# A change to a kernel

A Trainium2 kernel in raw Bass. Each change is traced through the code before it is run; then its result is given, and at the end why.

## The inputs

From the reference program:

~~~python
kernel_name = 'mk_adj_preln_d2_adj_r2_09d77f'
~~~

The reference program's inputs, by name, type and shape:

~~~text
x: float32 [32, 256, 128]
adj: float32 [256, 256]
L0_gnn_W: float32 [128, 128]
L0_gnn_a: float32 [256, 1]
L1_gnn_Wg0: float32 [128, 128]
L1_gnn_bg0: float32 [128]
L1_gnn_Wg1: float32 [128, 128]
L1_gnn_bg1: float32 [128]
L1_gnn_Wih: float32 [4, 512, 128]
L1_gnn_Whh: float32 [4, 512, 128]
L1_gnn_bih: float32 [4, 512]
L1_gnn_bhh: float32 [4, 512]
~~~

## The kernel

This version passes the check below. Parts that the changes do not touch are left out, as marked.

~~~python
import concourse.bass as bass
from concourse import mybir
from contextlib import ExitStack
def preln_gat_gcn_lstm_kernel(
    nc: bass.Bass,
    x: bass.AP,
    adj: bass.AP,
    adj_t: bass.AP,
    w_gat: bass.AP,
    w_gat_t: bass.AP,
    a_gat: bass.AP,
    w_gcn0: bass.AP,
# ... lines 13 to 20 left out
):
# ... lines 22 to 24 left out
    ACT = mybir.ActivationFunctionType
    B, N, D = x.shape
    P = 128
    assert D == P and N == 2 * P
    TILES = B * N // P
    PAIRS = B // 2
    NODES = B * N
    QUARTER = TILES // 4
    PN = 2 * N
    EPS = 1e-5
# ... lines 35 to 40 stand in the diff
    out_v = out.rearrange("b (u p) f -> p (b u) f", p=P)
    ctx = ExitStack()
    with ctx:
        def sb(name, shape, dt=fp32):
            return ctx.enter_context(nc.sbuf_tensor(name, shape, dt))
# ... lines 46 to 59 stand in the diff
        wext = sb("wext", [P, D + 1])
        wa2 = sb("wa2", [P, P])
        wt = sb("wt", [P, D])
        a12 = sb("a12", [P, 2])
# ... lines 64 to 97 stand in the diff
        psT = ps[:, 0, :]
        psW = ps[:, 1:3, 0:2 * (D + 1)]
        psS = ps[:, 3, :]
        psPT = ps[:, 4:6, :]
        psA = ps[:, 6:8, 0:2 * (D + 2)]
        x_in = [sem(f"x_in{c}") for c in range(4)]
        gat_w_in = sem("gat_w_in")
        adj_in = sem("adj_in")
        gcn_w_in = sem("gcn_w_in")
# ... lines 107 to 114 stand in the diff
        stats_ok = sem("stats_ok")
        ln_ok = sem("ln_ok")
        dve_step = sem("dve_step")
        a_y = sem("a_y")
        a_T = sem("a_T")
        a_hT = sem("a_hT")
        a_W = sem("a_W")
        a_S = sem("a_S")
        a_wh = sem("a_wh")
        a_t = sem("a_t")
        a_bias = sem("a_bias")
# ... lines 126 to 157 stand in the diff
                body(0)
# ... lines 159 to 170 stand in the diff
                    eng.wait_ge(s, n)
            else:
                eng.wait_ge(s, n)
        LSTM = [(1, 2), (2, 4), (3, 4), (4, 8)]
        def lstm_shape(p, nb):
            return N // p, nb * (N // p), B // (2 * nb)
        def gates_of(p):
            return GATES * p - 1
        gate_base, act_base, h_base = {}, {}, {}
        g0 = a0 = h0 = 0
# ... lines 181 to 186 left out
        h_total = h0
# ... lines 188 to 203 left out
        def _(sp):
# ... lines 205 to 210 left out
            with sp.Fori(0, PAIRS) as q:
                sp.wait_ge(d_out, q + 1)
                sp.dma_start(out_v[:, bass.ds(q * 4, 4), :], xs[:, bass.ds(q * 4, 4), :]).then_inc(stored, 16)
            sp.wait_ge(stored, 16 * PAIRS)
        @block.gpsimd
        def _(pool):
            n = 0
            def done(ins):
                nonlocal n
# ... lines 220 to 328 stand in the diff
                                    after(act, c_h[par], h_n, 0)
                                nc.scalar.activation(lw[:, par, g, 0:cols], ps[:, 4 * par + g, 0:cols],
# ... lines 331 to 339 stand in the diff
            n = 0
            def done(ins):
                nonlocal n
# ... lines 343 to 415 stand in the diff
                    nc.vector.reciprocal(rinv[:, :].rearrange("p (b u) -> p b u", b=2),
# ... lines 417 to 448 stand in the diff
                        ins = nc.vector.scalar_tensor_tensor(dst, ps[:, s, :], 0.0, hi.bitcast(fp32), ALU.max,
# ... lines 450 to 460 stand in the diff
                per = sum(2 * ((1 if k == 0 else 3) - 1 + 2) for k in range(p))
                def one(it):
                    s_n = 0
                    for k in range(p):
                        for par in range(2):
                            a_n = it * (gates_of(p) + p) + (act_base[p] + (0 if k == 0 else 4 + 5 * (k - 1)))
                            row = lambda r: lw[:, par, r, 0:cols]
                            def own(ins):
                                nonlocal s_n
                                s_n += 1
                                ins.then_inc(dve_step, 1)
                                dve.wait_ge(dve_step, it * per + (steps + s_n))
                            dve.wait_ge(c_act[par], a_n + 2)
                            if k == 0:
                                nc.vector.tensor_tensor(row(R_C), row(I), row(G), ALU.mult).then_inc(c_cell[par], 1)
                                dve.wait_ge(c_act[par], a_n + 4)
                            else:
                                own(nc.vector.tensor_tensor(row(R_IG), row(I), row(G), ALU.mult))
                                dve.wait_ge(c_act[par], a_n + 3)
                                own(nc.vector.tensor_tensor(row(R_C), row(F), row(R_C), ALU.mult))
                                nc.vector.tensor_tensor(row(R_C), row(R_C), row(R_IG), ALU.add
                                                        ).then_inc(c_cell[par], 1)
                                dve.wait_ge(c_act[par], a_n + 5)
                            own(nc.vector.tensor_tensor(row(R_H), row(O), row(R_TC), ALU.mult))
                            if k == p - 1:
                                hi = window_cols(h_hi, p, nb, it * 2 + par, k)
                                lo = window_cols(h_lo, p, nb, it * 2 + par, k)
                                src = like_cols(lw[:, par, R_H, :], p, nb)
                            else:
                                hi, lo = s_hi[:, par, 0:cols], s_lo[:, par, 0:cols]
                                src = row(R_H)
                            own(nc.vector.tensor_copy(hi, src))
                            nc.vector.tensor_tensor(lo, src, hi.bitcast(fp32), ALU.subtract).then_inc(c_h[par], 1)
# ... lines 494 to 587 stand in the diff
                            for u in range(2):
                                c = slice((2 * b + u) * P, (2 * b + u + 1) * P)
# ... lines 590 to 600 stand in the diff
                nw, cols, its = lstm_shape(p, nb)
                def one(it):
                    for k in range(p):
                        for par in range(2):
                            chunk = it * 2 + par
                            gates = [I, G, O] if k == 0 else [I, G, F, O]
                            if k == 0 and par == 0 and idx > 0:
                                pp, pnb = LSTM[idx - 1]
# ... lines 609 to 615 stand in the diff
                            for g in gates:
                                ins = product(dst(g), w(0, g), v, True, k == 0)
                                if k == 0:
                                    ins.then_inc(c_gate[par], 1)
                            if k > 0:
                                pe.wait_ge(c_h[par], it * p + (h_base[p] + k))
                                hv = (s_hi[:, par, 0:cols], s_lo[:, par, 0:cols])
                                for g in gates:
# ... lines 624 to 637 stand in the diff
    import concourse.bacc as bacc
    from concourse import mybir
    from concourse.bass_utils import run_bass_kernel_spmd
    x, adj, W = np.asarray(x), np.asarray(adj), np.asarray(L0_gnn_W)
    weight = lambda w: np.ascontiguousarray(np.asarray(w).transpose(2, 0, 1))
    bias = lambda b: np.ascontiguousarray(np.asarray(b).reshape(4, 4, 128).transpose(2, 0, 1))
    ins = {
        "x": x, "adj": adj, "adj_t": np.ascontiguousarray(adj.T), "w_gat": W, "w_gat_t": np.ascontiguousarray(W.T),
        "a_gat": np.ascontiguousarray(np.asarray(L0_gnn_a).reshape(2, 128).T), "w_gcn0": np.asarray(L1_gnn_Wg0), "b_gcn0": np.asarray(L1_gnn_bg0),
        "w_gcn1": np.asarray(L1_gnn_Wg1), "b_gcn1": np.asarray(L1_gnn_bg1), "w_ih_t": weight(L1_gnn_Wih),
# ... lines 648 to 658 left out
~~~

## The check

Each version is built for the chip and then run in the instruction-level simulator with its race detector on. The run must end, and the outputs must be finite and agree with the reference within bounds. A version can fail by a data race, a semaphore race, a deadlock, NaN or inf, wrong values, a read of memory that it has not written, or a refusal by the build. The simulator fills memory that was never written with NaN and refuses most reads of bytes that still belong to an earlier tile. The race detector takes semaphore waits and drains, with what follows from them, as order. Queue order serves between TensorE's matmuls and transposes, except in the row-tile case below; on another engine it does not order a compute instruction's write after an earlier compute instruction's read, whatever the distance. It also counts as data races, when nothing orders them, two engines on one PSUM bank and 32-partition quadrant, reads included; two matmuls from different row tiles of one tiling mode into one bank and quadrant; and two Pool instructions in which different Q7 cores both read or both write the same 16 partitions, the cores being counted from each operand's start partition. A wait on an engine's compute instruction covers its earlier compute instructions. Most reads of SBUF or PSUM bytes last written under another tensor's name are refused, padding included.

## Change 1, to the kernel above

~~~diff
--- before.py
+++ after.py
@@ -35,6 +35,7 @@
     SLOPE = 0.2
     MASKED = -1e30
     SKIPS = 4
+    GCN_LOADS = 10
     GATES = 4
     I, F, G, O = range(GATES)
     x_v = x.rearrange("b (u p) f -> p (b u) f", p=P)
@@ -46,14 +47,14 @@
         def sem(name):
             return ctx.enter_context(nc.semaphore(name))
         xs = sb("xs", [P, TILES, D])
-        h_hi = sb("h_hi", [P, NODES], fp32r)
-        h_lo = sb("h_lo", [P, NODES], fp32r)
         wl_hi = sb("wl_hi", [P, 2, SKIPS, GATES * D], fp32r)
         wl_lo = sb("wl_lo", [P, 2, SKIPS, GATES * D], fp32r)
         work = sb("work", [P, 8192])
         s_hi = sb("s_hi", [P, 4, 512], fp32r)
         s_lo = sb("s_lo", [P, 4, 512], fp32r)
-        wh = sb("wh", [P, 2, 4, D + 2])
+        v_norm = sb("v_norm", [P, 4, D])
+        adj_raw = sb("adj_raw", [P, 2, N])
+        adjT_raw = sb("adjT_raw", [P, 2, N])
         adj_neg = sb("adj_neg", [P, 2, N])
         adjT_hi = sb("adjT_hi", [P, 2, N], fp32r)
         adjT_lo = sb("adjT_lo", [P, 2, N], fp32r)
@@ -64,34 +65,43 @@
         wg_raw = sb("wg_raw", [P, 2, D])
         wg_hi = sb("wg_hi", [P, 2, D], fp32r)
         wg_lo = sb("wg_lo", [P, 2, D], fp32r)
-        brow = sb("brow", [64, 2, 512], fp32r)
-        ones64 = sb("ones64", [64, P], fp32r)
+        b_raw = sb("b_raw", [96, 2, D])
+        b_full = sb("b_full", [96, 2, D])
+        b0_parts = sb("b0_parts", [96, D], fp32r)
+        b1_parts = sb("b1_parts", [64, 4, D], fp32r)
+        rs_full = sb("rs_full", [P, N])
+        rs_parts = sb("rs_parts", [96, N], fp32r)
+        ones = sb("ones", [P, P], fp32r)
         ident = sb("ident", [P, P])
+        ident_r = sb("ident_r", [P, P], fp32r)
         bl_raw = sb("bl_raw", [P, 2, SKIPS * GATES])
         bl = sb("bl", [P, SKIPS * GATES])
         stats = sb("stats", [P, 2, TILES, 6])
-        mean = sb("mean", [P, 2, TILES])
-        rstd = sb("rstd", [P, 2, TILES])
+        shift = sb("shift", [P, 2, TILES])
+        scale = sb("scale", [P, 2, TILES])
         ln_a = sb("ln_a", [P, TILES])
         ln_b = sb("ln_b", [P, TILES])
         ln_c = sb("ln_c", [P, TILES])
         half = sb("half", [P, TILES])
-        m2 = sb("m2", [P, 2, 4])
+        m2 = sb("m2", [P, 3, 4])
         vtop = sb("vtop", [P, 4])
         vneg = sb("vneg", [P, 4])
         negm = sb("negm", [P, 4])
-        ebias = sb("ebias", [P, 2, 4, 2])
-        e_low = sb("e_low", [P, 4, N])
+        ebias = sb("ebias", [P, 3, 4, 2])
         rinv = sb("rinv", [P, 4])
+        with ExitStack() as early:
+            def sb_early(name, shape):
+                return early.enter_context(nc.sbuf_tensor(name, shape, fp32))
+            hT = sb_early("hT", [P, 512])
+            score = sb_early("score", [P, 3, 4, N])
+            e_one = sb_early("e_one", [P, 4, N])
+            e_low = sb_early("e_low", [P, 4, N])
+            prob = sb_early("prob", [P, 4, N])
+            pT = sb_early("pT", [P, 4, N])
+            wh = sb_early("wh", [P, 3, 4, D + 2])
+        h_hi = sb("h_hi", [P, NODES], fp32r)
+        h_lo = sb("h_lo", [P, NODES], fp32r)
         wraw = work[:, 0:4096].rearrange("p (w s g) -> p w s g", w=2, s=SKIPS)
-        tt = work[:, 4096:6144].rearrange("p (q k j) -> p q k j", q=2, k=4)
-        pT = work[:, 6144:7168].rearrange("p (k i) -> p k i", k=4)
-        yn = work[:, 7168:7680].rearrange("p (k f) -> p k f", k=4)
-        hT = work[:, 7680:8192]
-        braw = work[0:64, 4096:5120].rearrange("p (l n) -> p l n", l=2)
-        bhi = work[0:64, 5120:6144].rearrange("p (l n) -> p l n", l=2)
-        araw = work[:, 6144:6656].rearrange("p (u n) -> p u n", u=2)
-        araw2 = work[:, 6656:7168].rearrange("p (u n) -> p u n", u=2)
         lw = work[:, :].rearrange("p (q r n) -> p q r n", q=2, r=8)
         R_C, R_TC, R_IG, R_H = 4, 5, 6, 7
         ps = ctx.enter_context(nc.psum_tensor("ps", [P, 8, 512], fp32))
@@ -107,8 +117,12 @@
         lstm_w_in = sem("lstm_w_in")
         ident_ok = sem("ident_ok")
         pool_step = sem("pool_step")
-        braw_zero = sem("braw_zero")
-        consts_ok = sem("consts_ok")
+        b_zero = sem("b_zero")
+        ones_ok = sem("ones_ok")
+        rs_ps = sem("rs_ps")
+        rs_ok = sem("rs_ok")
+        adjT_ok = sem("adjT_ok")
+        b_ok = sem("b_ok")
         wa_ps = sem("wa_ps")
         wa_ok = sem("wa_ok")
         wl_ok = sem("wl_ok")
@@ -126,32 +140,30 @@
         a_exp = sem("a_exp")
         a_P = sem("a_P")
         a_PT = sem("a_PT")
-        a_pTa = sem("a_pTa")
-        a_pTd = sem("a_pTd")
+        a_pT = sem("a_pT")
         a_att = sem("a_att")
         a_x1 = sem("a_x1")
-        b_y = sem("b_y")
-        b_mm = [sem(f"b_mm{s}") for s in range(5)]
+        b_v = sem("b_v")
+        b_mm = [None] + [sem(f"b_mm{s}") for s in range(1, 5)]
         b_hi = [sem(f"b_hi{s}") for s in range(5)]
         b_lo = [sem(f"b_lo{s}") for s in range(5)]
         c_gate = [sem(f"c_gate{q}") for q in range(2)]
         c_act = [sem(f"c_act{q}") for q in range(2)]
         c_cell = [sem(f"c_cell{q}") for q in range(2)]
         c_h = [sem(f"c_h{q}") for q in range(2)]
-        d_h = sem("d_h")
         d_T = sem("d_T")
         d_out = sem("d_out")
         stored = sem("stored")
         def ticks(eng, depth, unroll, body):
             lead = depth + 1 + (PAIRS - depth - 1) % unroll
             for t in range(lead):
-                body(t, t % 2, lambda s, t=t: 0 <= t - s < PAIRS)
+                body(t, t, lambda s, t=t: 0 <= t - s < PAIRS)
             if PAIRS > lead:
                 with eng.Fori(0, (PAIRS - lead) // unroll) as it:
                     for k in range(unroll):
-                        body(it * unroll + (lead + k), (lead + k) % 2, lambda s: True)
+                        body(it * unroll + (lead + k), lead + k, lambda s: True)
             for t in range(PAIRS, PAIRS + depth):
-                body(t, t % 2, lambda s, t=t: 0 <= t - s < PAIRS)
+                body(t, t, lambda s, t=t: 0 <= t - s < PAIRS)
         def lstm_rounds(eng, p, its, body):
             first = 0
             if p == LSTM[0][0]:
@@ -159,12 +171,6 @@
                 first = 1
             with eng.Fori(first, its) as it:
                 body(it)
-        def pairs_two_by_two(eng, body):
-            for par in range(2):
-                body(par, par)
-            with eng.Fori(1, PAIRS // 2) as it:
-                for par in range(2):
-                    body(it * 2 + par, par)
         def after(eng, s, n, least):
             if isinstance(n, int):
                 if n > least:
@@ -220,109 +226,148 @@
                 n += 1
                 ins.then_inc(pool_step, 1)
                 pool.wait_ge(pool_step, n)
+            done(nc.gpsimd.memset(b_raw[:, :, :], 0.0))
+            nc.gpsimd.nop().then_inc(b_zero, 1)
             done(nc.gpsimd.memset(ident[:, :], 0.0))
             nc.gpsimd.affine_select(out=ident[:, :], in_=ident[:, :], compare_op=ALU.not_equal, fill=1.0, base=0,
                                     pattern=[[-1, P]], channel_multiplier=1).then_inc(ident_ok, 1)
+            nc.gpsimd.memset(wh[:, :, :, D + 1:D + 2], 1.0)
+            nc.gpsimd.memset(ones[:, :].bitcast(fp32), 1.0).then_inc(ones_ok, 1)
             done(nc.gpsimd.memset(half[:, :], -0.5))
-            def norm_scale(which, lo, cnt, steps, count):
-                st = stats[:, which, lo:lo + cnt, :]
+            def norm_scale(which, c):
+                nonlocal n
+                lo = c * QUARTER
+                st = stats[:, which, lo:lo + QUARTER, :]
                 me, qe, mo, qo = st[:, :, 1], st[:, :, 2], st[:, :, 4], st[:, :, 5]
-                a, b, c = (v[:, 0:cnt] for v in (ln_a, ln_b, ln_c))
-                sub = [
-                    lambda: nc.gpsimd.tensor_tensor(a, me, mo, ALU.add),
-                    lambda: nc.gpsimd.tensor_scalar(mean[:, which, lo:lo + cnt], a, 0.5, 0.0, ALU.mult, ALU.add),
-                    lambda: nc.gpsimd.tensor_tensor(b, me, mo, ALU.subtract),
-                    lambda: nc.gpsimd.tensor_tensor(c, b, b, ALU.mult),
-                    lambda: nc.gpsimd.tensor_scalar(c, c, 0.25, EPS, ALU.mult, ALU.add),
-                    lambda: nc.gpsimd.tensor_tensor(b, qe, qo, ALU.add),
-                    lambda: nc.gpsimd.tensor_scalar(b, b, 1.0 / D, 0.0, ALU.mult, ALU.add),
-                    lambda: nc.gpsimd.tensor_tensor(a, b, c, ALU.add),
-                    lambda: nc.gpsimd.tensor_tensor(rstd[:, which, lo:lo + cnt], a, half[:, 0:cnt], ALU.pow),
-                ]
-                for k, f in enumerate(sub[:-1]):
-                    f().then_inc(pool_step, 1)
-                    pool.wait_ge(pool_step, steps + (k + 1))
-                sub[-1]().then_inc(ln_ok, 1)
-                pool.wait_ge(ln_ok, count)
-                return len(sub) - 1
-            pool.wait_ge(stats_ok, TILES)
-            n += norm_scale(0, 0, TILES, n, 1)
+                a, b, d = (v[:, 0:QUARTER] for v in (ln_a, ln_b, ln_c))
+                sc, sh = scale[:, which, lo:lo + QUARTER], shift[:, which, lo:lo + QUARTER]
+                done(nc.gpsimd.tensor_tensor(b, me, mo, ALU.subtract))
+                done(nc.gpsimd.tensor_tensor(d, b, b, ALU.mult))
+                done(nc.gpsimd.tensor_scalar(d, d, 0.25, EPS, ALU.mult, ALU.add))
+                done(nc.gpsimd.tensor_tensor(b, qe, qo, ALU.add))
+                done(nc.gpsimd.tensor_scalar(b, b, 1.0 / D, 0.0, ALU.mult, ALU.add))
+                done(nc.gpsimd.tensor_tensor(a, b, d, ALU.add))
+                done(nc.gpsimd.tensor_tensor(sc, a, half[:, 0:QUARTER], ALU.pow))
+                done(nc.gpsimd.tensor_tensor(b, me, mo, ALU.add))
+                done(nc.gpsimd.tensor_scalar(b, b, -0.5, 0.0, ALU.mult, ALU.add))
+                nc.gpsimd.tensor_tensor(sh, b, sc, ALU.mult).then_inc(ln_ok, 1)
+                pool.wait_ge(ln_ok, which * 4 + c + 1)
+            for c in range(4):
+                pool.wait_ge(stats_ok, (c + 1) * QUARTER)
+                norm_scale(0, c)
+            pool.wait_ge(adj_in, 32)
+            done(nc.gpsimd.tensor_copy(adjT_hi[:, :, :], adjT_raw[:, :, :]))
+            nc.gpsimd.tensor_tensor(adjT_lo[:, :, :], adjT_raw[:, :, :], adjT_hi[:, :, :].bitcast(fp32),
+                                    ALU.subtract).then_inc(adjT_ok, 1)
+            pool.wait_ge(gcn_w_in, GCN_LOADS * 16)
+            done(nc.gpsimd.tensor_copy(wg_hi[:, :, :], wg_raw[:, :, :]))
+            nc.gpsimd.tensor_tensor(wg_lo[:, :, :], wg_raw[:, :, :], wg_hi[:, :, :].bitcast(fp32), ALU.subtract)
+            nc.gpsimd.tensor_copy(ident_r[:, :], ident[:, :])
+            nc.gpsimd.tensor_tensor(bl[:, :], bl_raw[:, 0], bl_raw[:, 1], ALU.add)
+            done(nc.gpsimd.tensor_copy(b_full[:, :, :].bitcast(fp32r), b_raw[:, :, :]))
+            done(nc.gpsimd.tensor_copy(b0_parts[0:32], b_full[0:32, 0]))
+            done(nc.gpsimd.tensor_tensor(b0_parts[32:64], b_raw[32:64, 0], b_full[32:64, 0], ALU.subtract))
+            done(nc.gpsimd.tensor_copy(b0_parts[64:96], b_full[64:96, 0]))
+            for k in range(4):
+                done(nc.gpsimd.tensor_copy(b1_parts[0:32, k], b_full[0:32, 1]))
+                done(nc.gpsimd.tensor_tensor(b1_parts[32:64, k], b_raw[32:64, 1], b_full[32:64, 1], ALU.subtract))
+            nc.gpsimd.nop().then_inc(b_ok, 1)
             pool.wait_ge(lstm_w_in, 32)
             for w in range(2):
                 done(nc.gpsimd.tensor_copy(wl_hi[:, w], wraw[:, w]))
                 nc.gpsimd.tensor_tensor(wl_lo[:, w], wraw[:, w], wl_hi[:, w].bitcast(fp32),
                                         ALU.subtract).then_inc(wl_ok, 1)
+                pool.wait_ge(wl_ok, w + 1)
             for c in range(4):
                 pool.wait_ge(stats_ok, TILES + (c + 1) * QUARTER)
-                n += norm_scale(1, c * QUARTER, QUARTER, n, c + 2)
+                norm_scale(1, c)
         @block.scalar
         def _(act):
             act.dma_start(wext[:, 0:D], w_gat).then_inc(gat_w_in, 16)
             act.dma_start(wt[:, :], w_gat_t).then_inc(gat_w_in, 16)
             act.dma_start(a12[:, :], a_gat).then_inc(gat_w_in, 16)
-            act.dma_start(araw, adj.rearrange("(u p) n -> p u n", p=P)).then_inc(adj_in, 16)
-            act.dma_start(araw2, adj_t.rearrange("(u p) n -> p u n", p=P)).then_inc(adj_in, 16)
+            act.dma_start(adj_raw[:, :, :], adj.rearrange("(u p) n -> p u n", p=P)).then_inc(adj_in, 16)
+            act.dma_start(adjT_raw[:, :, :], adj_t.rearrange("(u p) n -> p u n", p=P)).then_inc(adj_in, 16)
             act.dma_start(wg_raw[:, 0], w_gcn0).then_inc(gcn_w_in, 16)
             act.dma_start(wg_raw[:, 1], w_gcn1).then_inc(gcn_w_in, 16)
-            act.wait_ge(braw_zero, 1)
-            for l, b in enumerate((b_gcn0, b_gcn1)):
-                for r in (0, 32):
-                    for k in range(4):
-                        act.dma_start(braw[r:r + 1, l, k * D:(k + 1) * D],
-                                      b.rearrange("(o f) -> o f", o=1)).then_inc(gcn_w_in, 16)
             act.dma_start(bl_raw[:, 0], b_ih_t.rearrange("f s g -> f (s g)")).then_inc(gcn_w_in, 16)
             act.dma_start(bl_raw[:, 1], b_hh_t.rearrange("f s g -> f (s g)")).then_inc(gcn_w_in, 16)
-            def phase_a(t, par, live):
-                if live(4):
-                    act.wait_ge(a_PT, t - 3)
-                    after(act, a_att, t - 4, 0)
-                    nc.scalar.activation(pT[:, 0:2, :].rearrange("p k i -> p (k i)"), psPT[:, 0, :],
-                                         ACT.Copy).then_inc(a_pTa, 1)
-                if live(3):
-                    pp = (par + 1) % 2
-                    act.wait_ge(a_t, t - 2)
-                    act.wait_ge(a_bias, t - 2)
-                    after(act, a_P, t - 3, 0)
-                    for k in range(4):
-                        nc.scalar.activation(e_low[:, k], tt[:, pp, k], ACT.Exp, scale=SLOPE,
-                                             bias=ebias[:, pp, k, 1:2])
-                        ins = nc.scalar.activation(tt[:, pp, k], tt[:, pp, k], ACT.Exp,
-                                                   bias=ebias[:, pp, k, 0:1])
-                    ins.then_inc(a_exp, 1)
+            act.wait_ge(b_zero, 1)
+            for l, b in enumerate((b_gcn0, b_gcn1)):
+                for r in (0, 32, 64):
+                    act.dma_start(b_raw[r:r + 1, l, :], b.rearrange("(o f) -> o f", o=1)).then_inc(gcn_w_in, 16)
+            def normalise(which, q, s_v):
+                for k in range(4):
+                    i = q * 4 + k
+                    ins = nc.scalar.activation(v_norm[:, k, :],
+                                               xs[:, bass.ds(i, 1), :].rearrange("p o f -> p (o f)"), ACT.Relu,
+                                               scale=scale[:, which, bass.ds(i, 1)],
+                                               bias=shift[:, which, bass.ds(i, 1)])
+                ins.then_inc(s_v, 1)
+            def phase_a(t, ph, live):
                 if live(1):
                     act.wait_ge(a_T, t)
                     after(act, a_S, t - 1, 0)
-                    nc.scalar.activation(hT, psT, ACT.Relu).then_inc(a_hT, 1)
+                    nc.scalar.activation(hT[:, :], psT, ACT.Copy).then_inc(a_hT, 1)
+                if live(0):
+                    if isinstance(t, int):
+                        act.wait_ge(ln_ok, t * 4 // QUARTER + 1)
+                    after(act, a_T, t, 0)
+                    normalise(0, t, a_y)
                 if live(2):
-                    act.wait_ge(a_W, t - 1)
+                    m = (ph - 2) % 3
+                    act.wait_ge(a_bias, t - 1)
+                    after(act, a_P, t - 2, 0)
+                    for k in range(4):
+                        nc.scalar.activation(e_low[:, k], score[:, m, k], ACT.Exp, scale=SLOPE,
+                                             bias=ebias[:, m, k, 1:2])
+                        ins = nc.scalar.activation(e_one[:, k], score[:, m, k], ACT.Exp,
+                                                   bias=ebias[:, m, k, 0:1])
+                    ins.then_inc(a_exp, 1)
+                if live(1):
+                    act.wait_ge(a_W, t)
                     after(act, a_att, t - 3, 0)
                     nc.scalar.activation(
-                        wh[:, par, :, 0:D + 1].rearrange("p (b u) f -> p b u f", b=2),
+                        wh[:, (ph - 1) % 3, :, 0:D + 1].rearrange("p (b u) f -> p b u f", b=2),
                         psW.rearrange("p b (u f) -> p b u f", u=2), ACT.Copy).then_inc(a_wh, 1)
-            act.wait_ge(consts_ok, 1)
-            ticks(act, 4, 2, phase_a)
-            def phase_b(t, par, live):
-                for s in (4, 3, 2, 1, 0):
-                    if not live(s + 1):
+                if live(3):
+                    act.wait_ge(a_PT, t - 2)
+                    after(act, a_att, t - 3, 0)
+                    for b in range(2):
+                        ins = nc.scalar.activation(pT[:, 2 * b:2 * b + 2, :].rearrange("p k i -> p (k i)"),
+                                                   psPT[:, b, :], ACT.Copy)
+                    ins.then_inc(a_pT, 1)
+            act.wait_ge(ones_ok, 1)
+            ticks(act, 4, 3, phase_a)
+            def phase_b(t, ph, live):
+                for s in (4, 3, 2, 1):
+                    if not live(s):
                         continue
-                    act.wait_ge(b_mm[s], t - s)
+                    act.wait_ge(b_mm[s], t - s + 1)
                     if s == 4:
-                        dst = h_hi[:, bass.ds((t - 5) * PN, PN)]
+                        dst = h_hi[:, bass.ds((t - 4) * PN, PN)]
                     else:
                         dst = s_hi[:, s, :]
-                        after(act, b_mm[s + 1], t - s - 1, 0)
+                        after(act, b_mm[s + 1], t - s, 0)
                     nc.scalar.activation(dst, ps[:, s, :], ACT.Copy if s in (1, 3) else ACT.Relu).then_inc(b_hi[s], 1)
-            ticks(act, 5, 1, phase_b)
+                if live(0):
+                    after(act, b_lo[0], t, 0)
+                    normalise(1, t, b_v)
+            act.wait_ge(ln_ok, 8)
+            ticks(act, 4, 1, phase_b)
             act.wait_ge(wl_ok, 2)
             for p, nb in LSTM:
                 nw, cols, its = lstm_shape(p, nb)
                 def one(it):
+                    def cell_tanh(k, par):
+                        act.wait_ge(c_cell[par], it * p + (h_base[p] + k + 1))
+                        nc.scalar.activation(lw[:, par, R_TC, 0:cols], lw[:, par, R_C, 0:cols],
+                                             ACT.Tanh).then_inc(c_act[par], 1)
                     for k in range(p):
                         for par in range(2):
                             gates = [I, G, O] if k == 0 else [I, G, F, O]
                             g_n = it * gates_of(p) + gate_base[p] + (0 if k == 0 else 3 + 4 * (k - 1))
                             h_n = it * p + h_base[p]
-                            c_n = it * p + (h_base[p] + k + 1)
                             for j, g in enumerate(gates):
                                 act.wait_ge(c_gate[par], g_n + (j + 1))
                                 if k == 0 and j == 0:
@@ -331,9 +376,10 @@
                                                      ACT.Tanh if g == G else ACT.Sigmoid,
                                                      bias=bl[:, (p - 1) * GATES + g:(p - 1) * GATES + g + 1]
                                                      ).then_inc(c_act[par], 1)
-                            act.wait_ge(c_cell[par], c_n)
-                            nc.scalar.activation(lw[:, par, R_TC, 0:cols], lw[:, par, R_C, 0:cols],
-                                                 ACT.Tanh).then_inc(c_act[par], 1)
+                                if k == 0 and par == 1 and j == 0:
+                                    cell_tanh(0, 0)
+                            if k > 0 or par == 1:
+                                cell_tanh(k, par)
                 lstm_rounds(act, p, its, one)
         @block.vector
         def _(dve):
@@ -343,73 +389,53 @@
                 n += 1
                 ins.then_inc(dve_step, 1)
                 dve.wait_ge(dve_step, n)
-            nc.vector.memset(braw, 0.0).then_inc(braw_zero, 1)
-            nc.vector.memset(ones64[:, :].bitcast(fp32), 1.0)
-            nc.vector.memset(wh[:, :, :, D + 1:D + 2], 1.0)
             for c in range(4):
                 dve.wait_ge(x_in[c], 16)
-                with dve.Fori(c * (TILES // 4), (c + 1) * (TILES // 4)) as i:
-                    nc.vector.bn_stats(stats[:, 0, bass.ds(i, 1), :].rearrange("p o s -> p (o s)"),
-                                       xs[:, bass.ds(i, 1), :].rearrange("p o f -> p (o f)")).then_inc(stats_ok, 1)
-            dve.wait_ge(adj_in, 32)
-            nc.vector.tensor_scalar(adj_neg[:, :, :], araw, 0.0, MASKED, ALU.is_equal, ALU.mult)
-            done(nc.vector.tensor_copy(adjT_hi[:, :, :], araw2))
-            nc.vector.tensor_tensor(adjT_lo[:, :, :], araw2, adjT_hi[:, :, :].bitcast(fp32), ALU.subtract)
-            dve.wait_ge(gcn_w_in, 16 * 20)
-            done(nc.vector.tensor_copy(wg_hi[:, :, :], wg_raw[:, :, :]))
-            nc.vector.tensor_tensor(wg_lo[:, :, :], wg_raw[:, :, :], wg_hi[:, :, :].bitcast(fp32), ALU.subtract)
-            nc.vector.tensor_copy(brow[0:32], braw[0:32])
-            done(nc.vector.tensor_copy(bhi[32:64].bitcast(fp32r), braw[32:64]))
-            nc.vector.tensor_tensor(brow[32:64], braw[32:64], bhi[32:64], ALU.subtract)
-            nc.vector.tensor_tensor(bl[:, :], bl_raw[:, 0], bl_raw[:, 1], ALU.add).then_inc(consts_ok, 1)
-            dve.wait_ge(wa_ps, 1)
-            nc.vector.tensor_copy(wext[:, D:D + 1], ps[:, 0, 0:1])
-            nc.vector.tensor_copy(wa2[:, :], ps[:, 0, 1:2].to_broadcast([P, P])).then_inc(wa_ok, 1)
-            dve.wait_ge(consts_ok, 1)
-            def normalise(which, q, s_y, scores=None):
-                for k in range(4):
-                    i = q * 4 + k
-                    if k == 3 and scores is not None:
-                        dve.wait_ge(scores, q - 1)
-                    ins = nc.vector.tensor_scalar(yn[:, k, :],
-                                                  xs[:, bass.ds(i, 1), :].rearrange("p o f -> p (o f)"),
-                                                  mean[:, which, bass.ds(i, 1)], rstd[:, which, bass.ds(i, 1)],
-                                                  ALU.subtract, ALU.mult)
-                ins.then_inc(s_y, 1)
+                with dve.Fori(0, QUARTER // 8) as it:
+                    for k in range(8):
+                        i = it * 8 + (c * QUARTER + k)
+                        nc.vector.bn_stats(stats[:, 0, bass.ds(i, 1), :].rearrange("p o s -> p (o s)"),
+                                           xs[:, bass.ds(i, 1), :].rearrange("p o f -> p (o f)")
+                                           ).then_inc(stats_ok, 1)
+                if c == 0:
+                    dve.wait_ge(wa_ps, 1)
+                    nc.vector.tensor_copy(wext[:, D:D + 1], ps[:, 0, 0:1])
+                    nc.vector.tensor_copy(wa2[:, :], ps[:, 0, 1:2].to_broadcast([P, P])).then_inc(wa_ok, 1)
+                    dve.wait_ge(adj_in, 32)
+                    done(nc.vector.tensor_scalar(adj_neg[:, :, :], adj_raw[:, :, :], 0.0, MASKED, ALU.is_equal,
+                                                 ALU.mult))
             base = n
-            def phase_a(t, par, live):
-                pp = (par + 1) % 2
-                if live(4):
-                    dve.wait_ge(a_PT, t - 3)
-                    after(dve, a_att, t - 4, 0)
-                    nc.vector.tensor_copy(pT[:, 2:4, :].rearrange("p k i -> p (k i)"),
-                                          psPT[:, 1, :]).then_inc(a_pTd, 1)
-                if live(3):
-                    a1 = wh[:, pp, :, D]
-                    dve.wait_ge(a_wh, t - 2)
-                    dve.wait_ge(a_t, t - 2)
-                    nc.vector.tensor_tensor(vtop[:, :], m2[:, pp, :], a1, ALU.add).then_inc(dve_step, 1)
-                    dve.wait_ge(dve_step, (t - 3) * 3 + (base + 1))
+            def phase_a(t, ph, live):
+                def statistics(k):
+                    if live(5):
+                        if k == 0:
+                            dve.wait_ge(a_x1, (t - 5) * 2 + 2)
+                        i = (t - 5) * 4 + k
+                        nc.vector.bn_stats(stats[:, 1, bass.ds(i, 1), :].rearrange("p o s -> p (o s)"),
+                                           xs[:, bass.ds(i, 1), :].rearrange("p o f -> p (o f)")
+                                           ).then_inc(stats_ok, 1)
+                if live(2):
+                    m = (ph - 2) % 3
+                    a1 = wh[:, m, :, D]
+                    dve.wait_ge(a_wh, t - 1)
+                    dve.wait_ge(a_t, t - 1)
+                    nc.vector.tensor_tensor(vtop[:, :], m2[:, m, :], a1, ALU.add).then_inc(dve_step, 1)
+                    statistics(0)
+                    dve.wait_ge(dve_step, (t - 2) * 3 + (base + 1))
                     nc.vector.tensor_scalar(vneg[:, :], vtop[:, :], -SLOPE, None, ALU.mult).then_inc(dve_step, 1)
-                    dve.wait_ge(dve_step, (t - 3) * 3 + (base + 2))
+                    statistics(1)
+                    dve.wait_ge(dve_step, (t - 2) * 3 + (base + 2))
                     nc.vector.scalar_tensor_tensor(negm[:, :], vtop[:, :], -1.0, vneg[:, :], ALU.mult,
                                                    ALU.min).then_inc(dve_step, 1)
-                    dve.wait_ge(dve_step, (t - 3) * 3 + (base + 3))
-                    nc.vector.tensor_tensor(ebias[:, pp, :, 0], a1, negm[:, :], ALU.add)
-                    nc.vector.scalar_tensor_tensor(ebias[:, pp, :, 1], a1, SLOPE, negm[:, :], ALU.mult,
+                    statistics(2)
+                    dve.wait_ge(dve_step, (t - 2) * 3 + (base + 3))
+                    nc.vector.tensor_tensor(ebias[:, m, :, 0], a1, negm[:, :], ALU.add)
+                    nc.vector.scalar_tensor_tensor(ebias[:, m, :, 1], a1, SLOPE, negm[:, :], ALU.mult,
                                                    ALU.add).then_inc(a_bias, 1)
-                if live(0):
-                    after(dve, a_T, t, 0)
-                    normalise(0, t, a_y, a_S if live(2) else None)
-                if live(2):
-                    if not live(0):
-                        dve.wait_ge(a_S, t - 1)
+                    statistics(3)
+                else:
                     for k in range(4):
-                        b, u = k // 2, k % 2
-                        ins = nc.vector.tensor_tensor_reduce(
-                            out=tt[:, par, k], in0=psS[:, b * N:(b + 1) * N], in1=adj_neg[:, u, :], scale=1.0,
-                            scalar=-3e38, op0=ALU.add, op1=ALU.max, accum_out=m2[:, par, k:k + 1])
-                    ins.then_inc(a_t, 1)
+                        statistics(k)
                 if live(4):
                     dve.wait_ge(a_att, t - 3)
                     pa = psA.rearrange("p b (u f) -> p b u f", u=2)
@@ -417,32 +443,39 @@
                                          pa[:, :, :, D + 1]).then_inc(a_x1, 1)
                     dve.wait_ge(a_x1, (t - 4) * 2 + 1)
                     for k in range(4):
+                        if k == 3 and live(1):
+                            dve.wait_ge(a_S, t)
                         xt = xs[:, bass.ds((t - 4) * 4 + k, 1), :].rearrange("p o f -> p (o f)")
                         ins = nc.vector.scalar_tensor_tensor(xt, pa[:, k // 2, k % 2, 0:D], rinv[:, k:k + 1], xt,
                                                              ALU.mult, ALU.add)
                     ins.then_inc(a_x1, 1)
-                if live(3):
-                    dve.wait_ge(a_exp, t - 2)
-                    nc.vector.tensor_tensor(tt[:, pp], tt[:, pp], e_low[:, :, :], ALU.max).then_inc(a_P, 1)
-                if live(4):
-                    dve.wait_ge(a_x1, (t - 4) * 2 + 2)
+                if live(1):
+                    if not live(4):
+                        dve.wait_ge(a_S, t)
+                    m = (ph - 1) % 3
                     for k in range(4):
-                        nc.vector.bn_stats(stats[:, 1, bass.ds((t - 4) * 4 + k, 1), :].rearrange("p o s -> p (o s)"),
-                                           xs[:, bass.ds((t - 4) * 4 + k, 1), :].rearrange("p o f -> p (o f)")
-                                           ).then_inc(stats_ok, 1)
-            dve.wait_ge(ln_ok, 1)
-            ticks(dve, 4, 2, phase_a)
-            def phase_b(t, par, live):
-                for s in (4, 3, 2, 1, 0):
-                    if not live(s + 1):
+                        b, u = k // 2, k % 2
+                        ins = nc.vector.tensor_tensor_reduce(
+                            out=score[:, m, k], in0=psS[:, b * N:(b + 1) * N], in1=adj_neg[:, u, :], scale=1.0,
+                            scalar=-3e38, op0=ALU.add, op1=ALU.max, accum_out=m2[:, m, k:k + 1])
+                    ins.then_inc(a_t, 1)
+                if live(2):
+                    dve.wait_ge(a_exp, t - 1)
+                    after(dve, a_PT, t - 2, 0)
+                    nc.vector.tensor_tensor(prob[:, :, :], e_one[:, :, :], e_low[:, :, :],
+                                            ALU.max).then_inc(a_P, 1)
+            ticks(dve, 5, 3, phase_a)
+            def phase_b(t, ph, live):
+                for s in (4, 3, 2, 1):
+                    if not live(s):
                         continue
-                    dve.wait_ge(b_hi[s], t - s)
+                    dve.wait_ge(b_hi[s], t - s + 1)
                     if s == 4:
-                        hi = h_hi[:, bass.ds((t - 5) * PN, PN)]
-                        dst = h_lo[:, bass.ds((t - 5) * PN, PN)]
+                        hi = h_hi[:, bass.ds((t - 4) * PN, PN)]
+                        dst = h_lo[:, bass.ds((t - 4) * PN, PN)]
                     else:
                         hi, dst = s_hi[:, s, :], s_lo[:, s, :]
-                        after(dve, b_mm[s + 1], t - s - 1, 0)
+                        after(dve, b_mm[s + 1], t - s, 0)
                     if s in (1, 3):
                         ins = nc.vector.tensor_tensor(dst, ps[:, s, :], hi.bitcast(fp32), ALU.subtract)
                     else:
@@ -450,11 +483,20 @@
                                                              ALU.subtract)
                     ins.then_inc(b_lo[s], 1)
                 if live(0):
-                    after(dve, b_mm[0], t, 0)
-                    normalise(1, t, b_y)
-            dve.wait_ge(a_T, PAIRS)
-            dve.wait_ge(ln_ok, 5)
-            ticks(dve, 5, 1, phase_b)
+                    v = v_norm[:, :, :].rearrange("p k f -> p (k f)")
+                    dve.wait_ge(b_v, t + 1)
+                    after(dve, b_mm[1], t, 0)
+                    nc.vector.tensor_copy(s_hi[:, 0, :], v).then_inc(b_hi[0], 1)
+                    dve.wait_ge(b_hi[0], t + 1)
+                    nc.vector.tensor_tensor(s_lo[:, 0, :], v, s_hi[:, 0, :].bitcast(fp32),
+                                            ALU.subtract).then_inc(b_lo[0], 1)
+            dve.wait_ge(rs_ps, 1)
+            dve.wait_ge(a_x1, 2 * PAIRS)
+            done(nc.vector.tensor_copy(rs_full[:, :].bitcast(fp32r), ps[:, 5, 0:N]))
+            nc.vector.tensor_copy(rs_parts[0:64], rs_full[0:64])
+            nc.vector.tensor_tensor(rs_parts[64:96], ps[64:96, 5, 0:N], rs_full[64:96], ALU.subtract
+                                    ).then_inc(rs_ok, 1)
+            ticks(dve, 4, 1, phase_b)
             steps = n + 3 * PAIRS
             for p, nb in LSTM:
                 nw, cols, its = lstm_shape(p, nb)
@@ -494,94 +536,79 @@
                     assert s_n == per
                 lstm_rounds(dve, p, its, one)
                 steps += its * per
-            dve.wait_ge(c_h[0], h_total)
-            dve.wait_ge(c_h[1], h_total)
-            def join(q, par):
-                after(dve, d_T, q - 1, 0)
-                nc.vector.tensor_tensor(lw[:, par, 0, :], h_hi[:, bass.ds(q * PN, PN)].bitcast(fp32),
-                                        h_lo[:, bass.ds(q * PN, PN)].bitcast(fp32), ALU.add).then_inc(d_h, 1)
-            def finish(q, par):
-                dve.wait_ge(d_T, q + 1)
-                xq = xs[:, bass.ds(q * 4, 4), :].rearrange("p k f -> p (k f)")
-                nc.vector.tensor_tensor(xq, ps[:, par, :], xq, ALU.add).then_inc(d_out, 1)
-            join(0, 0)
-            join(1, 1)
-            finish(0, 0)
-            with dve.Fori(1, PAIRS // 2) as it:
-                for par in range(2):
-                    join(it * 2 + par, par)
-                    finish(it * 2 + (par - 1), 1 - par)
-            finish(PAIRS - 1, 1)
+            with dve.Fori(0, PAIRS // 4) as it:
+                for par in range(4):
+                    q = it * 4 + par
+                    dve.wait_ge(d_T, q + 1)
+                    xq = xs[:, bass.ds(q * 4, 4), :].rearrange("p k f -> p (k f)")
+                    nc.vector.tensor_tensor(xq, ps[:, par, :], xq, ALU.add).then_inc(d_out, 1)
         @block.tensor
         def _(pe):
             pe.wait_ge(gat_w_in, 48)
             nc.tensor.matmul(ps[:, 0, 0:2], wt[:, :], a12[:, :], start=True, stop=True).then_inc(wa_ps, 1)
             pe.wait_ge(ident_ok, 1)
             pe.wait_ge(wa_ok, 1)
-            def phase_a(t, par, live):
+            def phase_a(t, ph, live):
                 if live(4):
-                    pe.wait_ge(a_P, t - 3)
-                    after(pe, a_pTa, t - 4, 0)
-                    after(pe, a_pTd, t - 4, 0)
-                    for k in range(4):
-                        b, ui = k // 2, k % 2
-                        for uj in range(2):
-                            ins = nc.tensor.transpose(psPT[:, b, uj * N + ui * P:uj * N + (ui + 1) * P],
-                                                      tt[:, par, k, uj * P:(uj + 1) * P], ident[:, :])
-                    ins.then_inc(a_PT, 1)
-                if live(1):
-                    pe.wait_ge(a_y, t)
-                    after(pe, a_hT, t - 1, 0)
-                    for k in range(4):
-                        ins = nc.tensor.transpose(psT[:, k * P:(k + 1) * P], yn[:, k, :], ident[:, :])
-                    ins.then_inc(a_T, 1)
-                if live(2):
-                    pe.wait_ge(a_hT, t - 1)
-                    after(pe, a_wh, t - 2, 0)
-                    for k in range(4):
-                        ins = nc.tensor.matmul(psW[:, k // 2, (k % 2) * (D + 1):(k % 2 + 1) * (D + 1)],
-                                               hT[:, k * P:(k + 1) * P], wext[:, :], start=True, stop=True)
-                    ins.then_inc(a_W, 1)
-                    after(pe, a_t, t - 2, 0)
-                    nc.tensor.matmul(psS, wa2[:, :], hT, start=True, stop=True).then_inc(a_S, 1)
-                if live(4):
-                    pe.wait_ge(a_pTa, t - 3)
-                    pe.wait_ge(a_pTd, t - 3)
+                    pe.wait_ge(a_pT, t - 3)
                     after(pe, a_x1, (t - 4) * 2, 0)
                     for b in range(2):
                         for ui in range(2):
                             for uj in range(2):
                                 ins = nc.tensor.matmul(psA[:, b, ui * (D + 2):(ui + 1) * (D + 2)],
                                                        pT[:, 2 * b + uj, ui * P:(ui + 1) * P],
-                                                       wh[:, par, 2 * b + uj, :],
+                                                       wh[:, (ph - 4) % 3, 2 * b + uj, :],
                                                        start=(uj == 0), stop=(uj == 1))
                     ins.then_inc(a_att, 1)
-            ticks(pe, 4, 2, phase_a)
+                if live(1):
+                    pe.wait_ge(a_hT, t)
+                    after(pe, a_wh, t - 1, 0)
+                    for k in range(4):
+                        ins = nc.tensor.matmul(psW[:, k // 2, (k % 2) * (D + 1):(k % 2 + 1) * (D + 1)],
+                                               hT[:, k * P:(k + 1) * P], wext[:, :], start=True, stop=True)
+                    ins.then_inc(a_W, 1)
+                    after(pe, a_t, t - 1, 0)
+                    nc.tensor.matmul(psS, wa2[:, :], hT[:, :], start=True, stop=True).then_inc(a_S, 1)
+                if live(3):
+                    pe.wait_ge(a_P, t - 2)
+                    after(pe, a_pT, t - 3, 0)
+                    for k in range(4):
+                        b, ui = k // 2, k % 2
+                        for uj in range(2):
+                            ins = nc.tensor.transpose(psPT[:, b, uj * N + ui * P:uj * N + (ui + 1) * P],
+                                                      prob[:, k, uj * P:(uj + 1) * P], ident[:, :])
+                    ins.then_inc(a_PT, 1)
+                if live(0):
+                    pe.wait_ge(a_y, t + 1)
+                    after(pe, a_hT, t, 0)
+                    for k in range(4):
+                        ins = nc.tensor.transpose(psT[:, k * P:(k + 1) * P], v_norm[:, k, :], ident[:, :])
+                    ins.then_inc(a_T, 1)
+            ticks(pe, 4, 3, phase_a)
             def product(dst, w, v, start, stop):
                 for n_, (a, b) in enumerate(((w[0], v[0]), (w[1], v[0]), (w[0], v[1]))):
                     ins = nc.tensor.matmul(dst, a, b, start=start and n_ == 0, stop=stop and n_ == 2)
                 return ins
             def parts(s):
                 return s_hi[:, s, :], s_lo[:, s, :]
-            def phase_b(t, par, live):
-                for s in (4, 3, 2, 1, 0):
-                    if not live(s + 1):
+            def phase_b(t, ph, live):
+                for s in (4, 3, 2, 1):
+                    if not live(s):
                         continue
-                    after(pe, b_lo[s], t - s - 1, 0)
-                    if s == 0:
-                        pe.wait_ge(b_y, t)
-                        for k in range(4):
-                            ins = nc.tensor.transpose(ps[:, 0, k * P:(k + 1) * P], yn[:, k, :], ident[:, :])
-                        ins.then_inc(b_mm[0], 1)
-                        continue
-                    pe.wait_ge(b_lo[s - 1], t - s)
+                    after(pe, b_lo[s], t - s, 0)
+                    pe.wait_ge(b_lo[s - 1], t - s + 1)
                     hi, lo = parts(s - 1)
-                    if s in (1, 3):
-                        l = s // 2
-                        nc.tensor.matmul(ps[:, s, :], ones64[:, :], brow[:, l, :], start=True, stop=False)
+                    if s == 2:
+                        product(ps[:, s, :], (wg_hi[:, 0, :], wg_lo[:, 0, :]), (hi, lo), True, False)
+                        for b in range(2):
+                            ins = nc.tensor.matmul(ps[:, s, b * N:(b + 1) * N], b0_parts[:, :], rs_parts[:, :],
+                                                   start=False, stop=(b == 1))
+                    elif s == 3:
+                        nc.tensor.matmul(ps[:, s, :], ones[0:64, :], b1_parts[:, :, :].rearrange("p k f -> p (k f)"),
+                                         start=True, stop=False)
                         for k in range(4):
                             c = slice(k * P, (k + 1) * P)
-                            ins = product(ps[:, s, c], (hi[:, c], lo[:, c]), (wg_hi[:, l, :], wg_lo[:, l, :]),
+                            ins = product(ps[:, s, c], (hi[:, c], lo[:, c]), (wg_hi[:, 1, :], wg_lo[:, 1, :]),
                                           False, k == 3)
                     else:
                         for b in range(2):
@@ -590,11 +617,16 @@
                                 ins = product(ps[:, s, b * N:(b + 1) * N], (hi[:, c], lo[:, c]),
                                               (adjT_hi[:, u, :], adjT_lo[:, u, :]), u == 0, u == 1)
                     ins.then_inc(b_mm[s], 1)
-            pe.wait_ge(consts_ok, 1)
-            pe.wait_ge(a_x1, 2 * PAIRS)
-            pe.wait_ge(a_hT, PAIRS)
-            ticks(pe, 5, 1, phase_b)
-            for s in range(5):
+            pe.wait_ge(adjT_ok, 1)
+            pe.wait_ge(a_pT, PAIRS)
+            for j in range(4):
+                u, part = j % 2, (adjT_hi, adjT_lo)[j // 2]
+                ins = nc.tensor.matmul(ps[:, 5, 0:N], ones[:, :], part[:, u, :], start=(j == 0), stop=(j == 3))
+            ins.then_inc(rs_ps, 1)
+            pe.wait_ge(b_ok, 1)
+            pe.wait_ge(rs_ok, 1)
+            ticks(pe, 4, 1, phase_b)
+            for s in range(1, 5):
                 pe.wait_ge(b_lo[s], PAIRS)
             pe.wait_ge(wl_ok, 2)
             for idx, (p, nb) in enumerate(LSTM):
@@ -609,7 +641,7 @@
                                 for q in range(2):
                                     pe.wait_ge(c_h[q], it * (pp * nb // pnb) + (h_base[pp] + pp * nb // pnb))
                             a_n = it * (gates_of(p) + p) + act_base[p] + (0 if k == 0 else 5 * k - 2)
-                            after(pe, c_act[par], a_n, 0)
+                            after(pe, c_act[par], a_n - (1 if k == 0 else 0), 0)
                             w = lambda m, g: (wl_hi[:, m, p - 1, g * D:(g + 1) * D], wl_lo[:, m, p - 1, g * D:(g + 1) * D])
                             v = (window_cols(h_hi, p, nb, chunk, k), window_cols(h_lo, p, nb, chunk, k))
                             dst = lambda g: like_cols(ps[:, 4 * par + g, :], p, nb)
@@ -624,14 +656,16 @@
                                     product(ps[:, 4 * par + g, 0:cols], w(1, g), hv, False, True
                                             ).then_inc(c_gate[par], 1)
                 lstm_rounds(pe, p, its, one)
-            def turn(q, par):
-                pe.wait_ge(d_h, q + 1)
-                after(pe, d_out, q - 1, 0)
+            pe.wait_ge(c_h[0], h_total)
+            pe.wait_ge(c_h[1], h_total)
+            for q in range(PAIRS):
+                after(pe, d_out, q - 3, 0)
                 for k in range(4):
-                    ins = nc.tensor.transpose(ps[:, par, k * P:(k + 1) * P], lw[:, par, 0, k * P:(k + 1) * P],
-                                              ident[:, :])
+                    c = slice((4 * q + k) * P, (4 * q + k + 1) * P)
+                    dst = ps[:, q % 4, k * P:(k + 1) * P]
+                    nc.tensor.matmul(dst, h_hi[:, c], ident_r[:, :], start=True, stop=False)
+                    ins = nc.tensor.matmul(dst, h_lo[:, c], ident_r[:, :], start=False, stop=True)
                 ins.then_inc(d_T, 1)
-            pairs_two_by_two(pe, turn)
 def kernel(x, adj, L0_gnn_W, L0_gnn_a, L1_gnn_Wg0, L1_gnn_bg0, L1_gnn_Wg1, L1_gnn_bg1, L1_gnn_Wih, L1_gnn_Whh,
            L1_gnn_bih, L1_gnn_bhh):
     import numpy as np
~~~

### Trace

**1. Hunks, in order.**
- Constants: adds `GCN_LOADS = 10`.
- SBUF: adds `v_norm`, `adj_raw`, `adjT_raw`, the bias and row-sum buffers, `ones`, `ident_r`. `mean`/`rstd` become `shift`/`scale`. An `early` stack holds `hT`, `score`, `e_one`, `e_low`, `prob`, `pT`, `wh`, and `h_hi`/`h_lo` are allocated after it closes.
- Semaphores: adds `b_zero`, `ones_ok`, `rs_ps`, `rs_ok`, `adjT_ok`, `b_ok`, `a_pT`, `b_v`. Removes `consts_ok`, `braw_zero`, `a_pTa`, `a_pTd`, `b_y`, `d_h`.
- `ticks`: passes `ph` in place of `t % 2`. `pairs_two_by_two` goes.
- Pool: `norm_scale` per quarter for both norms, plus the weight, adjacency and bias splits.
- ACT: now does `normalise`; both phases are rescheduled; an LSTM tanh moves.
- DVE: statistics are unrolled by 8, phase A has depth 5, row sums are prepared, `join` goes.
- PE: phase order, `b0_parts`, row-sum matmuls in bank 5, the final accumulation with `ident_r` in banks 0 to 3.

**2. Shape and space.** `QUARTER // 8` with QUARTER = B/2 makes B a multiple of 16. At B = 64 the three node buffers (`xs`, `h_hi`, `h_lo`) take 192 KiB and the LSTM weights 32 KiB, too much, so B is taken as 32, with 16 checked as well. At B = 32: node buffers 98304; `wl_*` 32768; `work` 32768; `s_*` 16384; `v_norm` and the adjacency group 12288; GAT weights 1548; `wg_*` 3072; bias buffers 4608; row sums 2048; `ones` and identities 1536; `bl*` 192; `stats` 3072; `shift`/`scale` 1024; `ln_*`/`half` 1024; small buffers 208. The sum is 210844 against about 208 KiB (224 KiB less 16 KiB). The early group, 36960 bytes, lies under the 65536 of `h_hi` and `h_lo`. It fits, by about 2 KiB.

**3. Does the overlay allow a stale read?** `h_hi` is first written in phase B by ACT after `act.wait_ge(b_mm[s], ...)`. Those matmuls come after `pe.wait_ge(rs_ok, 1)`, and DVE raises that after `a_x1 >= 2*PAIRS`. By then the last reads of `wh`, `pT`, `prob` and `score` are over. The LSTM reads `h_hi` only where phase B wrote it. That chain closes the overlay.

**4. Is phase A free of deadlock?** With PAIRS = 16, depth 4 and unroll 3 give lead = 5 + 11 % 3 = 7, then 9 looped ticks. DVE's depth 5 gives 6 + 10 % 3 = 7. Slots use `ph % 3`, and t = 3·it + 7 + k keeps the same residue.
- Tick 0: ACT raises `a_y` to 1 after `ln_ok >= 1`; PE transposes, `a_T` = 1.
- Tick 1: ACT copies `hT` on `a_T >= 1`; PE makes W and S; DVE takes S on `a_S >= 1`; ACT copies `wh` on `a_W >= 1`.
- Tick 2: DVE gives `a_bias`, ACT `a_exp`, DVE `a_P`.
- Tick 3: PE transposes on `a_P >= 1`, ACT copies `pT`.
- Tick 4: PE attends on `a_pT >= 1`, and DVE updates `xs`.

Each wait is met by the same or an earlier tick with no cycle. `wh` has three slots: its reuse waits `a_att >= t - 3`, exactly the pair three back.

**5. Bias path.** DMA loads: 2 weights, 2 LSTM biases, 6 rows make 10, matching `GCN_LOADS`. `b_zero` follows a waited memset, and the ACT loads wait for it. Rows 0, 32 and 64 of `b0_parts` hold hi, lo, hi against `rs_parts` hi, hi, lo; the other rows are zero. Each Pool instruction keeps its operands on one start partition (0, 32 or 64), and where the start changes from one instruction to the next a `done` wait stands between them. The `b_ok` nop comes after a `done` wait. Nothing is unordered here.

**6. Who orders ACT's reads of `scale` and `shift`?** Pool writes them per quarter: `nc.gpsimd.tensor_tensor(sh, b, sc, ALU.mult).then_inc(ln_ok, 1)`, so quarter c is ready at `ln_ok = c + 1`. ACT reads `scale[:, which, bass.ds(i, 1)]` with i = 4t + k. Its only wait in phase A is

`if isinstance(t, int): act.wait_ge(ln_ok, t * 4 // QUARTER + 1)`

In the lead t is an int: at t = 0 the wait is 1, at t = 4 it is 16 // 16 + 1 = 2, at t = 6 it is 24 // 16 + 1 = 2. So when the lead ends ACT has observed `ln_ok >= 2`, covering tiles 0 to 31.

In the Fori t is `it * unroll + (lead + k)`, not an int, so the wait is not emitted. At t = 7 the tiles are 28 to 31, still covered. At t = 8 they are 32 to 35, quarter 2, which needs `ln_ok >= 3`. At t = 12 tile 48 needs 4. For B = 16: lead 5, QUARTER 8, the last lead wait is 16 // 8 + 1 = 3, and t = 6 reads tile 24, needing 4. Whether the gap exists there too is left open.

**7. Does another chain carry the order?** ACT's other phase A waits are on `a_T`, `a_S`, `a_bias`, `a_P`, `a_W`, `a_att`, `a_PT`. These come from PE and DVE.
- DVE before and during phase A waits on `x_in`, `wa_ps`, `adj_in` and phase A semaphores. The old `dve.wait_ge(ln_ok, 1)` before `ticks` is removed. DVE feeds Pool through `stats_ok`, which orders Pool after DVE and not the reverse.
- PE has seen only `ident_ok` from Pool, raised before any `norm_scale`; `adjT_ok` is waited on after PE's phase A.
- ACT's `b_zero` and `ones_ok` are also from before `norm_scale`, and `act.wait_ge(ln_ok, 8)` comes after phase A.

No path leads from Pool's writes for quarters 2 and 3 to ACT's reads. The engines run as independent processors synchronised only by semaphores, as the Trainium skill's architecture page states, so likely timing is not order.

**8. Would the bytes be bad in practice?** DVE finishes all 64 first statistics before phase A, and Pool's ten small instructions per quarter probably finish well before ACT's tick 8. Values would then be right, so NaN is unlikely. The race detector still sees a write and a read with no order between them.

**9. Remaining places.** Phase B waits `ln_ok >= 8` before its `normalise`, so the second norm is ordered. Row sums use bank 5 after `a_pT >= PAIRS`, when ACT has left it. In the final loop, PE waits for `d_out >= q - 3` before reusing bank q % 4, and both `c_h` semaphores precede it. These hold.

**10. Weighing.** The one fault found is the missing wait in the loop form of ACT's phase A. It is independent of schedule, since the ordering does not exist for quarters 2 and 3. The forecast is a data race on `scale`/`shift` between Pool and ACT.

Verdict before the run: it fails with a data race (chance of passing: 8 in 100).

### Result

The version failed with a data race.

~~~text
RaceCondition: Single-core race (core 0)
READ(shift) without proper synchronization with prior op WRITE(shift) which is Pool instruction #41, but this READ is only synchronized with Pool instructions through #31.
Prior Instruction I-157 :  PL TensorTensor wait:S[pool_step]>=30 out=[dt.float32@shift_set+32:[[128, 128], [1, 16]]] in=[dt.float32@ln_b_set:[[64, 128], [1, 16]], dt.float32@scale_set+32:[[128, 128], [1, 16]]] op=AluOpType.mult  update:S[ln_ok]++1
Current Instruction I-580 : ACT Activation out=[dt.float32@v_norm_set:[[512, 128], [1, 128]]] in=[dt.float32@xs_set:R[Activation_tmp_572][[8192, 128], [1, 128]], dt.float32@shift_set:R[Activation_tmp_576][[128, 128], [1, 1]], dt.float32@scale_set:R[Activation_tmp_578][[128, 128], [1, 1]], 0] func=ActivationFunctionType.Relu 
~~~

## Trying a fix

Step 6 found this fault. The message's Pool write #41 raises `ln_ok` to 3 for `shift` at +32; ACT is ordered only through #31, `ln_ok` 2. The same slip recurs at `rs_full`: its `done` waits `dve_step` 2, already passed by phase A's 48 increments.

~~~diff
--- before.py
+++ after.py
@@ -313,4 +313,6 @@
                     if isinstance(t, int):
                         act.wait_ge(ln_ok, t * 4 // QUARTER + 1)
+                    else:
+                        act.wait_ge(ln_ok, 4)
                     after(act, a_T, t, 0)
                     normalise(0, t, a_y)
@@ -494,4 +496,5 @@
             dve.wait_ge(a_x1, 2 * PAIRS)
             done(nc.vector.tensor_copy(rs_full[:, :].bitcast(fp32r), ps[:, 5, 0:N]))
+            dve.wait_ge(dve_step, n + 3 * PAIRS)
             nc.vector.tensor_copy(rs_parts[0:64], rs_full[0:64])
             nc.vector.tensor_tensor(rs_parts[64:96], ps[64:96, 5, 0:N], rs_full[64:96], ALU.subtract
~~~

Every looped read now follows all four first-norm quarters. DVE finishes those statistics before its phase A, so waiting for 4 closes no cycle. The `rs_full` wait asks for 2 + 48 = 50, exactly the copy's own increment, and matches `steps`. No memory or semaphore is added. The remaining risk is another fault hidden behind the first race, in the left-out lines or the rewritten phases. Chance of passing: 82 in 100.

The patched version passed the check.

The pass confirms that the two waits together satisfy the check at B = 32; the patched version was not run on a chip. The first hunk cures the reported race. Its 4 orders ticks 7 to 11 more strictly than their tiles need. The `rs_full` hunk follows from the count, but no run tested it alone. Its fault is not the same slip as the first: on `ln_ok` the loop emits no wait, while on `dve_step` the wait is emitted with a count already reached. Adding `3 * PAIRS` to `n` after phase A would mend the count instead, provided that `steps = n + 3 * PAIRS` then drops its own term; otherwise the LSTM's waits on `dve_step` would ask for 48 too many.

## Why change 1 failed

The deciding rule is that a wait emitted only for an int `t` orders the loop no further than the last count awaited in the lead. It comes from the guard `if isinstance(t, int):`. Before the change, `dve.wait_ge(ln_ok, 1)` came after a first norm done in one piece, and DVE did the normalising.

On a chip nothing orders the pair either; the Trainium skill's architecture page calls unsynchronised access a real hazard. Whether timing would expose it is not run.

The trace in hindsight. The forecast was right, and step 6 decided it with the reported cause; step 7 rightly found no other chain.

Step 5's "Nothing is unordered here" holds for Pool's bias copies but not for `rs_parts`, which it also names. Step 9 checks the row sums for bank 5 alone, which holds but is not enough. DVE's `n` is 1 before phase A, which adds 48 to `dve_step`. The later `done` on `rs_full` therefore waits for 2 when the value is already 49, so `rs_parts` reads `rs_full` with no effective wait. The Trainium skill's Vector engine page says the DRAIN does not make such a read safe. The patched version waits for 50, the copy's own increment. No run reported this second race or tested its wait alone, so it rests on the count.

Step 10's "The one fault found" thus missed one. Step 8's timing was a guess. The result settles B = 32.

To carry over. When a per-iteration wait is guarded by `isinstance(t, int)`, compute the last value awaited before the loop and compare it with what the looped trips read; if it falls short, look for another chain that carries the order. When a block steps a shared semaphore outside a counting helper, recount the helper's next wait.
